# A change to a kernel

A Trainium2 kernel in raw Bass. Each change is traced through the code before it is run; then its result is given, and at the end why.

## The inputs

The reference program's inputs, by name, type and shape:

~~~text
x: float32 [50000, 96]
src: int32 [50000]
dst: int32 [50000]
edge_attr_32: float32 [50000, 32]
L0_gnn_W: float32 [96, 96]
L0_gnn_b: float32 [96]
L1_gnn_W1_msg: float32 [96, 96]
L1_gnn_W1_edge: float32 [32, 96]
L1_gnn_W1_root: float32 [96, 96]
L1_gnn_b1: float32 [96]
L1_gnn_W2_msg: float32 [96, 96]
L1_gnn_W2_edge: float32 [32, 96]
L1_gnn_W2_root: float32 [96, 96]
L1_gnn_b2: float32 [96]
L2_gnn_W: float32 [96, 96]
L2_gnn_b: float32 [96]
L3_gnn_W: float32 [96, 96]
L3_gnn_att_src: float32 [96]
L3_gnn_att_dst: float32 [96]
L3_gnn_bias: float32 [96]
~~~

## The kernel

This version passes the check below. Parts that the changes do not touch are left out, as marked.

~~~python
import numpy as np
import concourse.bass as bass
from concourse import mybir
from contextlib import ExitStack
F32 = mybir.dt.float32
I32 = mybir.dt.int32
F16 = mybir.dt.float16
ALU = mybir.AluOpType
ACT = mybir.ActivationFunctionType
D = 96
DE = 32
# ... lines 12 to 17 stand in the diff
EP = NP
NCH = (K + Q - 1) // Q
FIX = K
TR = EP + 128
YW = D + 2
COUNT, ROW = D, D + 1
# ... lines 24 to 29 stand in the diff
LEAK_ATT = 0.2
assert N_NODES == N_EDGES and (NCH - 1) * Q < K <= NCH * Q and K < 1 << BITS
class Kept:
    pass
class Stage(ExitStack):
    def __init__(self, nc):
        super().__init__()
        self.nc, self.sems = nc, []
    def sem(self, name):
        self.sems.append(self.enter_context(self.nc.semaphore(name)))
        return self.sems[-1]
def tiles(c):
    return min(Q, K - c * Q) if c < NCH else 1
def cols(c):
    first = c * Q if c < NCH else FIX
    return slice(first, first + tiles(c))
# ... lines 46 to 49 left out
STARTS = [b * Q for b in range(NCH - 1)] + [NCH * Q - 8, NCH * Q - 4, NCH * Q - 2, K, K + 1]
NL = len(STARTS) - 2
def width(c):
    return STARTS[c + 1] - STARTS[c]
def span(c):
    return slice(STARTS[c], STARTS[c + 1])
def part_of(table, c):
    if c < NL:
        return table[0:EP, :].rearrange("(p k) d -> p k d", p=128)[:, span(c), :]
    return table[EP:TR, :].rearrange("(p k) d -> p k d", k=1)
def place(G, c):
    slot, first = STARTS[c] // Q % G.shape[1], STARTS[c] % Q
    return G[:, slot, first:first + width(c), :]
# ... lines 63 to 75 stand in the diff
    return [step] if 0 <= step < NL else [NL] if step == NL + late else []
def kept_in(s, slots):
    return sum(STARTS[c] // Q % slots == s for c in range(NL))
def rounds(n, s, of):
    return (n - s + of - 1) // of
# ... lines 81 to 84 left out
    for first, last in zip(firsts, lasts):
# ... lines 86 to 102 left out
def norm_stats(dve, tile_of, n, st, mv, u, done):
# ... lines 104 to 108 left out
    last.then_inc(done, 1)
def norm_shift(dve, mv, rstd, shift, u, n, done):
    dve.scalar_tensor_tensor(shift[:, u, 0:n], mv[:, u, 0:n, 0], -1.0, rstd[:, u, 0:n],
                             ALU.mult, ALU.mult).then_inc(done, 1)
# ... lines 113 to 117 left out
def segment_kernel(nc, x, src_k, dst_ext, dst_before, starts, edge_k, W0, b0, W1m, W1e, W1r, b1, W2m, W2e, W2r, b2,
                   Wg, bg, Wa, att, ba, out):
    ctx = ExitStack()
    with ctx:
        def sb(name, shape, dt=F32):
            return ctx.enter_context(nc.sbuf_tensor(name, shape, dt))
        def sem(name):
            return ctx.enter_context(nc.semaphore(name))
        dram = lambda name, shape: nc.dram_tensor(name, shape, F32).ap()
        xs = dram("xs", (NP, YW))
        t1, r1 = dram("t1", (TR, D)), dram("r1", (TR, D))
        t2, r2 = dram("t2", (TR, D)), dram("r2", (TR, D))
        t3 = dram("t3", (TR, 2 * D))
# ... lines 131 to 136 stand in the diff
        k.ident = sb("ident", [128, 128])
        k.before = sb("before", [128, 128])
        k.iota_lo = sb("iota_lo", [128, KP], F16)
        k.iota_hi = sb("iota_hi", [128, 128], F16)
        k.pid = sb("pid", [128, 1])
# ... lines 142 to 144 left out
        k.src = sb("src", [128, K], I32)
        k.nidx = sb("nidx", [128, K + 1], I32)
        k.dstf = sb("dstf", [128, K])
        k.next_same = sb("next_same", [128, K])
        k.dead = sb("dead", [128, K])
# ... lines 150 to 152 left out
        k.carry_from = sb("carry_from", [128, 128])
        k.carry_into = sb("carry_into", [128, 128])
        k.through = sb("through", [D, 128])
# ... lines 156 to 167 stand in the diff
        layer1(nc, k, fourth, third, "b", t2, r2, h1b, edge_k, W2e, (t3,), None)
        k.own = sb("own", [128, K + 1, 2])
        third.close()
# ... lines 171 to 177 stand in the diff
        def sb(name, shape, dt=F32):
            return ctx.enter_context(nc.sbuf_tensor("nu_" + name, shape, dt))
        def ps(name):
            return ctx.enter_context(nc.psum_tensor("nu_" + name, [128, 512], F32))
        def sem(name):
            return stage.sem("nu_" + name)
# ... lines 184 to 192 left out
        lo = sb("lo", [128, K])
        t = sb("t", [128, K])
        ti = sb("ti", [128, K], I32)
# ... lines 196 to 199 left out
        hot_lo = sb("hot_lo", [128, 2, Q, KP], F16)
        hot_hi = sb("hot_hi", [128, 2, Q, 128], F16)
        half_all = sb("half_all", [128, 1])
        nid = sb("nid", [128, K])
        summed = sb("summed", [128, K])
        zero_nodes = sb("zero_nodes", [128, K])
# ... lines 206 to 211 stand in the diff
        consts = sem("consts")
        zeroed = sem("zeroed")
# ... lines 214 to 218 left out
        tallied = sem("tallied")
        padded = sem("padded")
        start_known = sem("start_known")
        row_sums = sem("row_sums")
        row_offs = sem("row_offs")
# ... lines 224 to 229 stand in the diff
        def _(sp):
            sp.dma_start(dcur[:, :], flat(1)).then_inc(k.dst_in, 16)
            sp.dma_start(dnext[:, :], flat(2)).then_inc(k.dst_in, 16)
# ... lines 233 to 241 stand in the diff
                      allow_small_or_imprecise_dtypes=True).then_inc(consts, 1)
            pool.iota(k.iota_hi[:, :], [[1, 128]], base=0, channel_multiplier=0,
# ... lines 244 to 246 left out
            pool.iota(k.pid[:, :], [[1, 1]], base=0, channel_multiplier=1,
# ... lines 248 to 251 left out
            pool.memset(k.ident[:, :], 0.0).then_inc(zeroed, 1)
            pool.wait_ge(zeroed, 2)
            pool.affine_select(out=k.before[:, :], in_=k.before[:, :], compare_op=ALU.is_gt, fill=0.0,
# ... lines 255 to 260 stand in the diff
            pool.indirect_dma_start(E[:, :], None, windows_of,
                                    bass.IndirectOffsetOnAxis(first_free[:, 0:1], 1)).then_inc(windows, 16)
        @block.vector
        def _(dve):
# ... lines 265 to 285 left out
            dve.tensor_scalar(from_lo[:, :], lo[:, :], -1.0, 0.5, ALU.mult, ALU.add).then_inc(keyed, 1)
# ... lines 287 to 309 left out
            for c in range(NCH):
                if c >= 2:
                    dve.wait_ge(tallied, c - 1)
# ... lines 313 to 323 left out
            dve.wait_ge(tallied, NCH)
# ... lines 325 to 345 left out
        def _(act):
            act.wait_ge(consts, 7)
            act.wait_ge(keyed, 1)
            for c in range(NCH):
                if c >= 2:
                    act.wait_ge(tallied, c - 1)
                for q in range(EXACT, tiles(c)):
                    made = act.activation(hot_lo[:, c % 2, q, :], k.iota_lo[:, :], ACT.Sign,
                                          bias=from_lo[:, c * Q + q:c * Q + q + 1])
                made.then_inc(upto_ready, 1)
        @block.tensor
        def _(pe):
# ... lines 358 to 360 left out
            for c in range(NCH):
# ... lines 362 to 366 left out
                for q in range(EXACT, tiles(c)):
                    done = pe.matmul(psU[:, 0:KP], hot_hi[:, c % 2, q, :], hot_lo[:, c % 2, q, :],
                                     start=c == 0 and q == EXACT, stop=c == NCH - 1 and q == tiles(c) - 1)
                done.then_inc(tallied, 1)
            pe.wait_ge(row_sums, 1)
            pe.matmul(psO[:, 1:2], k.before[:, :], summed[:, K - 1:K], start=True, stop=True).then_inc(row_offs, 1)
def entry(nc, k, stage, x, dst_before, starts, xs, b0):
    RING = 8
# ... lines 375 to 381 stand in the diff
            return ctx.enter_context(nc.sbuf_tensor("en_" + name, shape, dt))
        def ps(name, banks=1):
            return ctx.enter_context(nc.psum_tensor("en_" + name, [128, banks * 512], F32))
        def sem(name):
            return stage.sem("en_" + name)
        dprev = sb("dprev", [128, 1], I32)
        ends = sb("ends", [128, 2, 128], I32)
        f = sb("f", [128, K + 1])
        s_hi = sb("s_hi", [128, K])
        s_from = sb("s_from", [128, K])
        hi = sb("hi", [128, K + 1])
        lo = sb("lo", [128, K + 1])
# ... lines 394 to 416 stand in the diff
        consts = sem("consts")
        keyed = sem("keyed")
        s_signs = sem("s_signs")
        s_hot = sem("s_hot")
# ... lines 421 to 432 stand in the diff
        x_out = [sem(f"x_out{u}") for u in range(YRING)]
        placed = [k.sem(f"en_placed{s}") for s in range(RING)]
        block = ctx.enter_context(nc.Block())
        @block.sync
        def _(sp):
            sp.dma_start(dprev[:, :], dst_before).then_inc(loaded, 16)
            sp.dma_start(ends[:, 0, :], starts[0:1, :].to_broadcast([128, 128])).then_inc(loaded, 16)
            sp.dma_start(ends[:, 1, :], starts[1:2, :].to_broadcast([128, 128])).then_inc(loaded, 16)
            sp.dma_start(b0r[:, :], b0.to_broadcast([128, D])).then_inc(loaded, 16)
            def load(c):
                u = c % YRING
                if c >= YRING:
                    sp.wait_ge(x_out[u], 16 * (c // YRING))
                sp.dma_start(y[:, u, 0:tiles(c), 0:D], rows(x, c)).then_inc(x_in[u], 16)
            for c in range(YRING - 1):
                load(c)
            for c in range(NCH):
                sp.wait_ge(scaled, c + 1)
                sp.wait_ge(headed, c + 1)
                sp.dma_start(rows(xs, c), y[:, c % YRING, 0:tiles(c), :]).then_inc(x_out[c % YRING], 16)
                if c + YRING - 1 < NCH:
                    load(c + YRING - 1)
            for u in range(YRING):
                sp.wait_ge(x_out[u], 16 * rounds(NCH, u, YRING))
        @block.gpsimd
        def _(pool):
            pool.memset(after[:, :], 1.0).then_inc(consts, 1)
# ... lines 460 to 466 stand in the diff
                    pool.wait_ge(s_tallied, NHOT)
                    pool.wait_ge(tallied, NHOT + 1)
                for q in range(tiles(c)):
                    at = cols(c).start + q
                    pool.indirect_dma_start(k.O[:, at, :], None, x,
                                            bass.IndirectOffsetOnAxis(k.nidx[:, at:at + 1], 0))\
# ... lines 473 to 478 stand in the diff
            dve.drain()
# ... lines 480 to 485 stand in the diff
            dve.tensor_tensor(k.cont[:, 1:K], k.dstf[:, 1:K], k.dstf[:, 0:K - 1], ALU.is_equal)
            dve.memset(k.cont[:, 0:1], 0.0)
# ... lines 488 to 497 left out
            dve.tensor_tensor(k.dead[:, :], f[:, 0:K], t[:, 0:K], ALU.mult)
            dve.drain()
            dve.tensor_tensor(k.lastok[:, :], t[:, 0:K], k.dead[:, :], ALU.subtract)
            dve.scalar_tensor_tensor(hi[:, 0:K], k.dead[:, :], 1.0, k.iota_lo[:, 0:K], ALU.mult, ALU.mult,
                                     accum_out=dcol[:, :])
# ... lines 503 to 508 stand in the diff
            dve.drain()
            dve.scalar_tensor_tensor(hi[:, 0:K], hi[:, 0:K], 1.0, row[:, :], ALU.add, ALU.mult)
            dve.scalar_tensor_tensor(hi[:, FIX:FIX + 1], hi[:, FIX:FIX + 1], 1.0, k.has_dead[:, :],
# ... lines 512 to 515 left out
            for c in range(NHOT + 1):
                u, n = c % 2, hots(c)
                at = slice(hot_at(c), hot_at(c) + n)
                alike = lambda keys: (iota_hi.unsqueeze(1).to_broadcast([128, n, 128]),
                                      keys[:, at].unsqueeze(2).to_broadcast([128, n, 128]), ALU.is_equal)
                if c < NHOT:
                    if c >= 2:
                        dve.wait_ge(s_tallied, c - 1)
                    dve.tensor_tensor(hot_s_hi[:, u, 0:n, :], *alike(s_hi)).then_inc(s_hot, 1)
                if c >= 2:
# ... lines 526 to 566 stand in the diff
            dve.scalar_tensor_tensor(k.carry_into[:, :], ends[:, 1, :], k.dstf[:, 0:1], after[:, :],
                                     ALU.is_equal, ALU.mult)
            dve.memset(shifted[:, 0:1], 0.0)
            dve.tensor_tensor(shifted[:, 1:128], ends[0:D, 1, 0:127], ends[0:D, 0, 1:128], ALU.is_equal)
            dve.tensor_tensor(k.through[:, :], ends[0:D, 0, :], ends[0:D, 1, :], ALU.is_equal)
            dve.drain()
# ... lines 573 to 582 stand in the diff
            for c in range(NHOT + 1):
                u, n = c % 2, hots(c)
                if c < NHOT:
                    if c >= 2:
                        act.wait_ge(s_tallied, c - 1)
                    for q in range(n):
                        made = act.activation(hot_s_lo[:, u, q, :], k.iota_lo[:, :], ACT.Sign,
                                              bias=s_from[:, c * HOT + q:c * HOT + q + 1])
                    made.then_inc(s_signs, 1)
# ... lines 592 to 607 stand in the diff
                u, n = c % 2, hots(c)
# ... lines 609 to 628 stand in the diff
    with ctx:
        def sb(name, shape, dt=F32):
            return ctx.enter_context(nc.sbuf_tensor("l0_" + name, shape, dt))
        def ps(name, banks):
            return ctx.enter_context(nc.psum_tensor("l0_" + name, [128, banks * 512], F32))
# ... lines 634 to 639 stand in the diff
        inv = sb("inv", [128, 4, Q])
        st = sb("st", [128, Q, 6])
# ... lines 642 to 647 left out
        psS, psX, psN, psP = ps("psS", 1), ps("psX", 1), ps("psN", 2), ps("psP", 4)
        N = psN[:, :].rearrange("p (q d) -> p q d", q=Q)
# ... lines 650 to 656 stand in the diff
        chained = sem("chained")
        carried = sem("carried")
        counted = sem("counted")
        turned_s = sem("turned_s")
# ... lines 661 to 664 left out
        rooted = sem("rooted")
# ... lines 666 to 675 left out
        block = ctx.enter_context(nc.Block())
        @block.sync
        def _(sp):
            clear(sp, old.sems)
            sp.dma_start(w0[:, :], W0).then_inc(weights, 16)
# ... lines 681 to 687 stand in the diff
                c = t - 2
                if c >= 0:
                    u, n = c % 2, width(c)
                    sp.wait_ge(taken, c + 1)
                    sp.dma_start(part_of(t1, c), tr_out[:, u, 0:n, 0:D]).then_inc(stored[u], 16)
                    sp.dma_start(part_of(r1, c), tr_out[:, u, 0:n, D:2 * D]).then_inc(stored[u], 16)
            for u in range(2):
# ... lines 695 to 701 stand in the diff
                    pool.wait_ge(counted, c - SLOTS + 1)
                    pool.wait_ge(chained, c - SLOTS + 2)
                    pool.wait_ge(kept[s], 16 * (c // SLOTS))
                for q in range(width(c)):
                    at = STARTS[c] + q
                    pool.indirect_dma_start(tile(c)[:, q, :], None, xs,
                                            bass.IndirectOffsetOnAxis(k.src[:, at:at + 1], 0))\
                        .then_inc(gathered.of(c), 16)
            for s in range(SLOTS):
                pool.wait_ge(kept[s], 16 * kept_in(s, SLOTS))
            pool.indirect_dma_start(F[:, 0, :], None, hist, bass.IndirectOffsetOnAxis(k.hrow[:, 0:1], 0))\
                .then_inc(headed, 16)
        @block.vector
# ... lines 715 to 724 stand in the diff
                    if at:
                        before = S[:, q - 1, 0:ROW] if q else tile(c - 1)[:, width(c - 1) - 1, 0:ROW]
                        done = dve.scalar_tensor_tensor(S[:, q, 0:ROW], before, k.cont[:, at:at + 1],
                                                        S[:, q, 0:ROW], ALU.mult, ALU.add)
                        if q < width(c) - 1:
                            dve.drain()
                done.then_inc(chained, 1)
            def close():
                dve.wait_ge(carried, 1)
                dve.wait_ge(headed, 16)
# ... lines 735 to 740 stand in the diff
                if c < NL:
                    dve.tensor_tensor(v, v, k.lastok[:, span(c)], ALU.mult)
                    dve.drain()
                dve.wait_ge(mixed, c + 1)
                for q in range(n):
                    at = STARTS[c] + q
# ... lines 747 to 751 left out
            def factors(c):
                u, n = c % 2, width(c)
                dve.wait_ge(rooted, c + 1)
# ... lines 755 to 757 left out
            for t in range(LAST + 1):
                if t < NL:
                    chain(t)
                if 1 <= t < NL + 2:
                    join(t - 1)
# ... lines 763 to 768 stand in the diff
                act.wait_ge(chained, c + 1)
                if c >= 4:
                    act.wait_ge(joined, c - 3)
                act.activation(inv[:, c % 4, 0:width(c)], tile(c)[:, :, COUNT], ACT.Sqrt).then_inc(counted, 1)
            def root(c):
                u, n = c % 2, width(c)
                act.wait_ge(measured, c + 1)
                act.activation(rstd[:, u, 0:n], mv[:, u, 0:n, 1], ACT.Sqrt, bias=k.eps[:, :]).then_inc(rooted, 1)
# ... lines 777 to 780 left out
            def copy(c, i, psum, to, turned, multiplied, copied):
                part = parts(c)[i]
                lanes = slice(part[0] * 128, (part[-1] + 1) * 128)
                act.wait_ge(turned, fours(c) + i + 1)
                if c >= 2:
                    act.wait_ge(multiplied, c - 1)
                act.activation(to[0:D, c % 2, lanes], psum[0:D, 0:len(part) * 128], ACT.Copy).then_inc(copied, 1)
            def take(c):
# ... lines 789 to 798 left out
                else:
                    act.activation(tr_out[:, u, 0, :], P[:, 0, 0:2 * D], ACT.Copy).then_inc(taken, 1)
            act.wait_ge(ready, 1)
            for t in range(LAST + 1):
# ... lines 803 to 814 left out
                if t == NL + 1:
                    copy(NL, 0, psS, sT, turned_s, mixed, copied_s)
                    count(NL)
                    root(NL)
                    apply(NL)
# ... lines 820 to 826 stand in the diff
                    pe.wait_ge(copied, fours(c) + i)
                turn(pe, psum, lambda q: tile_of(part[q]), len(part), k.ident).then_inc(turned, 1)
            def turn_s(c, i):
                pe.wait_ge(chained, c + 1)
                turn_half(c, i, psS, lambda q: tile(c)[:, q, 0:D], copied_s, turned_s)
# ... lines 832 to 834 left out
            def mix(c):
                pe.wait_ge(copied_s, fours(c + 1))
# ... lines 837 to 841 left out
            def multiply(c):
                pe.wait_ge(copied_x, fours(c + 1))
# ... lines 844 to 865 left out
def layer1(nc, k, stage, old, name, table, root_rows, hist, edge_k, We, to, node):
    first = name == "a"
    SLOTS = 4
    HELD = 3
    ctx = ExitStack()
    with ctx:
        def sb(tag, shape, dt=F32):
            return ctx.enter_context(nc.sbuf_tensor(f"l1{name}_{tag}", shape, dt))
        def ps(tag, banks):
            return ctx.enter_context(nc.psum_tensor(f"l1{name}_{tag}", [128, banks * 512], F32))
        def sem(tag):
            return stage.sem(f"l1{name}_{tag}")
# ... lines 878 to 884 left out
        if first:
# ... lines 886 to 889 left out
            psT, psP = ps("psT", 2), ps("psP", 4)
# ... lines 891 to 902 left out
        weights = sem("weights")
        ready = sem("ready")
        gathered = Landed(k, f"l1{name}", SLOTS)
        kept = [sem(f"kept{s}") for s in range(SLOTS)]
# ... lines 907 to 912 left out
        chained = sem("chained")
# ... lines 914 to 918 left out
        if first:
            turned, copied, multiplied = sem("turned"), sem("copied"), sem("multiplied")
            taken_t, taken_r = sem("taken_t"), sem("taken_r")
        else:
            measured, rooted, factored, normed = sem("measured"), sem("rooted"), sem("factored"), sem("normed")
            relued, exped, weighted = sem("relued"), sem("exped"), sem("weighted")
        tile = lambda c: place(G, c) if c < NL else F[:, :, :]
        V = lambda c: E[STARTS[c] // Q % WAYS][:, STARTS[c] % Q:STARTS[c] % Q + width(c), 0:D]
        LAST = NL + 1
        block = ctx.enter_context(nc.Block())
        @block.sync
        def _(sp):
            clear(sp, old.sems)
            sp.dma_start(we[:, :], We).then_inc(weights, 16)
            if first:
                Wm, Wr, b = node
                sp.dma_start(w[0:D, 0:D], Wm).then_inc(weights, 16)
                sp.dma_start(w[0:D, D:2 * D], Wr).then_inc(weights, 16)
                sp.dma_start(w[D:D + 1, D:2 * D], b).then_inc(weights, 16)
            def load(c):
# ... lines 939 to 942 left out
                if c >= HELD:
                    sp.wait_ge(turned if first else joined, c - HELD + 1)
# ... lines 945 to 955 left out
            def keep(h):
                sp.wait_ge(chained, h + 1)
                sp.dma_start(part_of(hist, h), tile(h)).then_inc(kept[STARTS[h] // Q % SLOTS], 16)
# ... lines 959 to 991 left out
        def _(dve):
# ... lines 993 to 996 left out
            def chain(c):
                S = tile(c)
                by = S if first else V(c)
# ... lines 1000 to 1009 left out
                for q in range(width(c)):
                    at = STARTS[c] + q
                    if at:
                        before = S[:, q - 1, :] if q else tile(c - 1)[:, width(c - 1) - 1, :]
                        done = dve.scalar_tensor_tensor(S[:, q, :], before, k.restart[:, at:at + 1], by[:, q, :],
# ... lines 1015 to 1125 left out
        def _(pe):
            pe.wait_ge(weights, 64 if first else 16)
            pe.wait_ge(ready, 1)
            def edges(c):
# ... lines 1130 to 1136 left out
                for a in range(0, width(c), 4):
# ... lines 1138 to 1142 left out
                    for i in range(n):
                        part = edge[:, at // 4, (at % 4 + i) * 128:(at % 4 + i + 1) * 128]
# ... lines 1145 to 1174 left out
def layer2(nc, k, stage, old, table, hist, t4, Wg, bg, Wa, att, ba):
    SLOTS = 3
    W2 = 2 * D
    ctx = ExitStack()
    with ctx:
        def sb(name, shape, dt=F32):
            return ctx.enter_context(nc.sbuf_tensor("l2_" + name, shape, dt))
        def ps(name, banks):
            return ctx.enter_context(nc.psum_tensor("l2_" + name, [128, banks * 512], F32))
        def sem(name):
            return stage.sem("l2_" + name)
# ... lines 1186 to 1201 left out
        psT, psX, psN, psP = ps("psT", 2), ps("psX", 2), ps("psN", 2), ps("psP", 2)
# ... lines 1203 to 1210 left out
        weights = sem("weights")
# ... lines 1212 to 1214 left out
        gathered = Landed(k, "l2", SLOTS)
        kept = [sem(f"kept{s}") for s in range(SLOTS)]
        headed = k.sem("l2_headed")
        chained = sem("chained")
# ... lines 1219 to 1227 left out
        rooted = sem("rooted")
# ... lines 1229 to 1237 left out
        LATE = 0
        LAST = NL + LATE + 6
        block = ctx.enter_context(nc.Block())
# ... lines 1241 to 1276 left out
        def _(dve):
# ... lines 1278 to 1284 left out
            def chain(c):
                S = tile(c)
                dve.wait_ge(gathered.of(c), gathered.by(c))
                dve.drain()
                for q in range(width(c)):
                    at = STARTS[c] + q
                    if at:
                        before = S[:, q - 1, :] if q else tile(c - 1)[:, width(c - 1) - 1, :]
                        done = dve.scalar_tensor_tensor(S[:, q, :], before, k.cont[:, at:at + 1], S[:, q, :],
# ... lines 1294 to 1444 left out
def layer3(nc, k, stage, t4, hist, out):
    SLOTS = 4
# ... lines 1447 to 1449 left out
    with ctx:
        def sb(name, shape, dt=F32):
            return ctx.enter_context(nc.sbuf_tensor("l3_" + name, shape, dt))
        def ps(name):
            return ctx.enter_context(nc.psum_tensor("l3_" + name, [128, 512], F32))
        def sem(name):
            return stage.sem("l3_" + name)
# ... lines 1457 to 1485 left out
        gathered = Landed(k, "l3", SLOTS)
        kept = [sem(f"kept{s}") for s in range(SLOTS)]
# ... lines 1488 to 1492 left out
        scaled = sem("scaled")
        exped = sem("exped")
        chained = sem("chained")
# ... lines 1496 to 1499 left out
        turned = sem("turned")
# ... lines 1501 to 1508 left out
        rooted = sem("rooted")
# ... lines 1510 to 1514 left out
        block = ctx.enter_context(nc.Block())
# ... lines 1516 to 1562 left out
        def _(dve):
# ... lines 1564 to 1579 left out
            def score(c):
                u, at, n = c % 2, STARTS[c], width(c)
                S = tile(c)
# ... lines 1583 to 1607 left out
            def chain(c):
                S, u = tile(c), c % 2
                dve.wait_ge(scaled, c + 1)
                for q in range(width(c)):
                    if c or q:
                        before = S[:, q - 1, 0:W3] if q else tile(c - 1)[:, width(c - 1) - 1, 0:W3]
                        done = dve.scalar_tensor_tensor(S[:, q, 0:W3], before, ex[:, u, 0, q:q + 1], S[:, q, 0:W3],
# ... lines 1615 to 1756 left out
def kernel(**inputs):
# ... lines 1758 to 1761 left out
    def put(name, array):
        arrays[name] = np.ascontiguousarray(array)
        return nc.dram_tensor(name, arrays[name].shape, mybir.dt.from_np(arrays[name].dtype),
                              kind="ExternalInput").ap()
    src, dst = (np.concatenate([np.asarray(inputs[name]), np.full(EP - N_EDGES, N_NODES, np.int32)])
# ... lines 1767 to 1770 left out
    dst_ext = np.concatenate([np.full(1, -1, np.int32), dst, np.full(1, NP, np.int32)])
    starts = np.stack([dst.reshape(128, K)[:, 0], dst.reshape(128, K)[:, K - 1]])
    attr = np.concatenate([np.asarray(inputs["edge_attr_32"]), np.zeros((EP - N_EDGES, DE), np.float32)])
    weights = {}
# ... lines 1775 to 1778 left out
        weights[name] = a.reshape(1, D) if a.ndim == 1 else a
# ... lines 1780 to 1788 left out
~~~

## The check

Each version is built for the chip and then run in the instruction-level simulator with its race detector on. The run must end, and the outputs must be finite and agree with the reference within bounds. A version can fail by a data race, a semaphore race, a deadlock, NaN or inf, wrong values, a read of memory that it has not written, or a refusal by the build. The simulator fills memory that was never written with NaN and refuses most reads of bytes that still belong to an earlier tile. The race detector takes semaphore waits and drains, with what follows from them, as order. Queue order serves between TensorE's matmuls and transposes, except in the row-tile case below; on another engine it does not order a compute instruction's write after an earlier compute instruction's read, whatever the distance. It also counts as data races, when nothing orders them, two engines on one PSUM bank and 32-partition quadrant, reads included; two matmuls from different row tiles of one tiling mode into one bank and quadrant; and two Pool instructions in which different Q7 cores both read or both write the same 16 partitions, the cores being counted from each operand's start partition. A wait on an engine's compute instruction covers its earlier compute instructions. Most reads of SBUF or PSUM bytes last written under another tensor's name are refused, padding included.

## Change 1, to the kernel above

~~~diff
--- before.py
+++ after.py
@@ -12,6 +12,8 @@
 Q = 8
 N_NODES = 50000
 N_EDGES = 50000
+RAW = 8
+LATE = 43
 K = 391
 KP = K + K % 2
 NP = 128 * K
@@ -24,6 +26,7 @@
 BITS = 9
 BIG = 1.0e38
 FAR = 1 << 20
+WHOLE = 1.5 * (1 << 23)
 LN_EPS = 1e-5
 MSG_EPS = 1e-7
 LEAK = 0.01
@@ -63,13 +66,14 @@
 def fours(c):
     return sum((width(i) + 3) // 4 for i in range(c))
 class Landed:
-    def __init__(self, k, name, slots):
+    def __init__(self, k, name, slots, first=0):
+        self.first = first
         self.slots = [k.sem(f"{name}_gathered{s}") for s in range(slots)]
         self.late = [k.sem(f"{name}_late{c}") for c in range(NCH, NL)]
     def of(self, c):
         return self.slots[c % len(self.slots)] if c < NCH else self.late[c - NCH]
     def by(self, c):
-        return 16 * (c // len(self.slots) * Q + width(c)) if c < NCH else 16 * width(c)
+        return 16 * ((c - self.first) // len(self.slots) * Q + width(c)) if c < NCH else 16 * width(c)
 def entering(step):
     return range(NCH - 1, NL) if step == NCH - 1 else range(step, min(step + 1, NCH - 1))
 def due(step, late):
@@ -131,6 +135,7 @@
         t4 = dram("t4", (TR, D + 2))
         h0, h1, h2, h3 = (dram(f"h{i}", (EP, w)) for i, w in enumerate((YW, D, 2 * D, YW)))
         h1b = dram("h1b", (EP, D))
+        xraw = dram("xraw", (128 * RAW * Q, D))
         k = Kept()
         k.sem = sem
         first, second, third, fourth, fifth = (ctx.enter_context(Stage(nc)) for _ in range(5))
@@ -156,12 +161,13 @@
         k.has_dead = sb("has_dead", [128, 1])
         k.no_carry = sb("no_carry", [128, 1])
         k.hrow = sb("hrow", [128, 1], I32)
+        k.raw_factor = sb("raw_factor", [128, RAW * Q])
         k.dst_in = sem("dst_in")
         k.src_in = sem("src_in")
-        numbering(nc, k, first, src_k, dst_ext)
+        numbering(nc, k, first, src_k, dst_ext, x, xraw)
         k.O = sb("O", [128, K + 1, D])
         entry(nc, k, first, x, dst_before, starts, xs, b0)
-        layer0(nc, k, second, first, xs, h0, t1, r1, W0, W1m, W1r, b1)
+        layer0(nc, k, second, first, x, xraw, xs, h0, t1, r1, W0, b0, W1m, W1r, b1)
         first.close()
         layer1(nc, k, third, second, "a", t1, r1, h1, edge_k, W1e, (t2, r2), (W2m, W2r, b2))
         second.close()
@@ -171,7 +177,7 @@
         layer2(nc, k, fifth, fourth, t3, h2, t4, Wg, bg, Wa, att, ba)
         fourth.close()
         layer3(nc, k, fifth, t4, h3, out)
-def numbering(nc, k, stage, src_k, dst_ext):
+def numbering(nc, k, stage, src_k, dst_ext, x, xraw):
     EXACT = 3
     ctx = ExitStack()
     with ctx:
@@ -206,6 +212,7 @@
         fp = sb("fp", [128, 1])
         first_free = sb("first_free", [128, 1], I32)
         E = sb("E", [128, K])
+        raw = sb("raw", [128, RAW, Q, D])
         psC, psU, psO = ps("psC"), ps("psU"), ps("psO")
         table = nc.dram_tensor("nu_table", (NP + K, 1), F32).ap()
         windows_of = table[0:NP, :].rearrange("(p k) d -> p (k d)", p=128)
@@ -224,6 +231,9 @@
         listed = sem("listed")
         in_table = sem("in_table")
         windows = k.sem("nu_windows")
+        raw_in = [k.sem(f"nu_raw_in{h}") for h in range(2)]
+        raw_out = sem("raw_out")
+        raw_half = lambda h: range(h * RAW // 2, (h + 1) * RAW // 2)
         block = ctx.enter_context(nc.Block())
         flat = lambda at: dst_ext[at:at + EP].rearrange("(p j) -> p j", p=128)
         @block.sync
@@ -233,9 +243,14 @@
             sp.dma_start(k.src[:, :], src_k).then_inc(k.src_in, 16)
             sp.wait_ge(consts, 3)
             sp.dma_start(table[NP:NP + K, :].rearrange("(p k) d -> p (k d)", p=1), nid[0:1, :]).then_inc(padded, 16)
-            sp.wait_ge(k.src_in, 16)
+            raw_rows = xraw.rearrange("(p c q) d -> p c q d", p=128, q=Q)
+            for h in range(2):
+                part = slice(raw_half(h)[0], raw_half(h)[-1] + 1)
+                sp.wait_ge(raw_in[h], 16 * Q * len(raw_half(h)))
+                sp.dma_start(raw_rows[:, part, :, :], raw[:, part, :, :]).then_inc(raw_out, 16)
             sp.wait_ge(listed, 1)
             sp.dma_start(table[0:NP, :].rearrange("(p k) d -> p (k d)", p=128), zero_nodes[:, :]).then_inc(in_table, 16)
+            sp.wait_ge(raw_out, 32)
         @block.gpsimd
         def _(pool):
             pool.iota(k.iota_lo[:, :], [[1, KP]], base=0, channel_multiplier=0,
@@ -255,6 +270,14 @@
                                base=0, pattern=[[1, 128]], channel_multiplier=-1).then_inc(consts, 1)
             pool.affine_select(out=k.ident[:, :], in_=k.ident[:, :], compare_op=ALU.not_equal, fill=1.0,
                                base=0, pattern=[[-1, 128]], channel_multiplier=1).then_inc(consts, 1)
+            pool.wait_ge(k.src_in, 16)
+            for h in range(2):
+                for c in raw_half(h):
+                    for q in range(Q):
+                        at = c * Q + q
+                        pool.indirect_dma_start(raw[:, c, q, :], None, x,
+                                                bass.IndirectOffsetOnAxis(k.src[:, at:at + 1], 0))\
+                            .then_inc(raw_in[h], 16)
             pool.wait_ge(start_known, 1)
             pool.wait_ge(padded, 16)
             pool.wait_ge(in_table, 16)
@@ -375,7 +398,10 @@
     HOT = 4
     NHOT = (K + HOT - 1) // HOT
     YRING = 4
-    HELD_BACK = NCH - 7
+    HELD_BACK = 36
+    TILES = RAW * Q
+    GROUPS = TILES // HOT
+    LOOKS = 3
     ctx = ExitStack()
     with ctx:
         def sb(name, shape, dt=F32):
@@ -394,23 +420,32 @@
         t = sb("t", [128, K + 1])
         ti = sb("ti", [128, K + 1], I32)
         dcol = sb("dcol", [128, 1])
+        pid_1 = sb("pid_1", [128, 1])
         after = sb("after", [128, 128])
         shifted = sb("shifted", [D, 128])
         row = sb("row", [128, K])
         inv_out = sb("inv_out", [128, K])
         b0r = sb("b0r", [128, D])
+        ident_16 = sb("ident_16", [128, 128], F16)
+        s_lo = sb("s_lo", [128, TILES])
+        found = sb("found", [128, 2, TILES])
+        picked = sb("picked", [128, KP], F16)
+        table = sb("table", [128, 2, 2, KP], F16)
+        low_bits = sb("low_bits", [128, K], I32)
         y = sb("y", [128, YRING, Q, YW])
-        spare = k.O[:, HELD_BACK * Q:K, :].rearrange("p a b -> p (a b)")
+        spare = k.O[:, HELD_BACK * Q:LATE * Q, :].rearrange("p a b -> p (a b)")
+        turned_hi = k.O[:, LATE * Q:K, :].rearrange("p a b -> p (a b)")[:, 0:TILES * 64].bitcast(F16)
         halves = lambda at, n: spare[:, at // 2:(at + n) // 2].bitcast(F16)
         width = 2 * HOT * KP
         hots = lambda c: min(HOT, K - c * HOT) if c < NHOT else 1
         hot_at = lambda c: c * HOT if c < NHOT else FIX
         hot_s_lo = halves(0, width).rearrange("p (u q j) -> p u q j", u=2, q=HOT)
         hot_lo = halves(width, width).rearrange("p (u q j) -> p u q j", u=2, q=HOT)
-        hot_s_hi, hot_hi, hot_hi_p, hot_hi_k = (
+        hot_s_hi, hot_hi, hot_hi_p = (
             halves(2 * width + i * 2 * HOT * 128, 2 * HOT * 128).rearrange("p (u q j) -> p u q j", u=2, q=HOT)
-            for i in range(4))
-        psS, psA, psB, psI, psC = ps("psS"), ps("psA"), ps("psB"), ps("psI"), ps("psC")
+            for i in range(3))
+        psS, psA, psB, psI, psC, psT = ps("psS"), ps("psA"), ps("psB"), ps("psI"), ps("psC"), ps("psT")
+        psL = [ps("psL0"), ps("psL1")]
         iota_lo, iota_hi = psI[:, 0:KP // 2].bitcast(F16), psI[:, KP // 2:KP // 2 + 64].bitcast(F16)
         factor, b0p = psC[:, 0:K], psC[:, K:K + D]
         loaded = sem("loaded")
@@ -421,12 +456,18 @@
         s_tallied = sem("s_tallied")
         hot = sem("hot")
         weighted_p = sem("weighted_p")
-        weighted_k = sem("weighted_k")
+        weighted_lo = sem("weighted_lo")
         tallied = sem("tallied")
+        ident_ready = sem("ident_ready")
+        src_turned = sem("src_turned")
+        src_copied = sem("src_copied")
+        tabled = sem("tabled")
+        spread = sem("spread")
+        looked = sem("looked")
+        raw_rooted = sem("raw_rooted")
         floored = sem("floored")
         rooted = sem("rooted")
         placed_rows = sem("placed_rows")
-        copied_b = sem("copied_b")
         x_in = [sem(f"x_in{u}") for u in range(YRING)]
         scaled = sem("scaled")
         headed = sem("headed")
@@ -460,7 +501,7 @@
             pool.wait_ge(consts, 1)
             pool.affine_select(out=after[:, :], in_=after[:, :], compare_op=ALU.is_gt, fill=0.0,
                                base=0, pattern=[[-1, 128]], channel_multiplier=1).then_inc(consts, 1)
-            for c in range(NCH + 1):
+            for c in range(LATE):
                 if c >= RING:
                     pool.wait_ge(placed[c % RING], 128 * (c // RING))
                 if c == HELD_BACK:
@@ -473,6 +514,8 @@
                         .then_inc(placed[c % RING], 16)
         @block.vector
         def _(dve):
+            dve.tensor_copy(ident_16[:, :], k.ident[:, :]).then_inc(ident_ready, 1)
+            dve.memset(table[:, :, :, :], 0.0)
             dve.tensor_copy(psI[:, 0:KP // 2], k.iota_lo[:, :].bitcast(F32))
             dve.tensor_copy(psI[:, KP // 2:KP // 2 + 64], k.iota_hi[:, :].bitcast(F32))
             dve.tensor_copy(f[:, 0:K], k.src[:, :])
@@ -480,6 +523,7 @@
             split(dve, f[:, 0:K], s_hi[:, :], lo[:, 0:K], t[:, 0:K], ti[:, 0:K])
             dve.drain()
             dve.tensor_scalar(s_from[:, :], lo[:, 0:K], -1.0, 0.5, ALU.mult, ALU.add).then_inc(keyed, 1)
+            dve.tensor_copy(s_lo[:, :], lo[:, 0:TILES])
             dve.wait_ge(loaded, 64)
             dve.wait_ge(consts, 2)
             dve.tensor_tensor(k.no_carry[:, :], k.dstf[:, 0:1], dprev[:, :], ALU.is_equal)
@@ -503,6 +547,7 @@
             dve.scalar_tensor_tensor(lo[:, 0:K], k.dead[:, :], 1.0, k.dead[:, :], ALU.mult, ALU.mult,
                                      accum_out=k.has_dead[:, :])
             dve.tensor_scalar(row[:, :], k.dead[:, :], -1.0, 1.0, ALU.mult, ALU.add)
+            dve.tensor_scalar(pid_1[:, :], k.pid[:, :], 1.0, None, ALU.add)
             dve.tensor_copy(f[:, :], k.nidx[:, :])
             dve.drain()
             split(dve, f[:, :], hi[:, :], lo[:, :], t[:, :], ti[:, :])
@@ -526,41 +571,24 @@
                     dve.wait_ge(tallied, c - 1)
                 dve.tensor_tensor(hot_hi[:, u, 0:n, :], *alike(hi)).then_inc(hot, 1)
                 for q in range(n):
-                    dve.tensor_scalar(hot_lo[:, u, q, :], iota_lo, lo[:, at.start + q:at.start + q + 1],
-                                      None, ALU.is_equal)
-                dve.drain()
-                column = iota_lo if c < NHOT else k.pid
-                at = at if c < NHOT else slice(0, 1)
-                dve.tensor_tensor(hot_hi_k[:, u, 0:n, :], hot_hi[:, u, 0:n, :],
-                                  column[:, at].unsqueeze(2).to_broadcast([128, n, 128]), ALU.mult)\
-                   .then_inc(weighted_k, 1)
+                    weight = float(c * HOT + q + 1) if c < NHOT else pid_1[:, 0:1]
+                    made = dve.tensor_scalar(hot_lo[:, u, q, :], iota_lo, lo[:, at.start + q:at.start + q + 1],
+                                             weight, ALU.is_equal, ALU.mult)
+                made.then_inc(weighted_lo, 1)
+            def write_table(i, values):
+                dve.tensor_copy(ti[:, 0:K], values)
+                dve.drain()
+                dve.tensor_scalar(low_bits[:, :], ti[:, 0:K], 255, None, ALU.bitwise_and)
+                dve.drain()
+                dve.tensor_copy(table[:, i, 1, 0:K], low_bits[:, :])
+                dve.tensor_tensor(table[:, i, 0, 0:K], values, low_bits[:, :], ALU.subtract).then_inc(tabled, 1)
+            def look(n):
+                i, tile = n // TILES, n % TILES
+                dve.wait_ge(spread, n + 1)
+                dve.scalar_tensor_tensor(picked[:, 0:K], iota_lo[:, 0:K], s_lo[:, tile:tile + 1], psL[n % 2][:, 0:K],
+                                         ALU.is_equal, ALU.mult, accum_out=found[:, i, tile:tile + 1])\
+                   .then_inc(looked, 1)
             dve.memset(y[:, :, :, COUNT:COUNT + 1], 1.0)
-            dve.wait_ge(s_tallied, NHOT)
-            dve.tensor_copy(t[:, 0:K], psS[:, 0:K])
-            dve.drain()
-            dve.tensor_tensor(inv_out[:, 1:K], t[:, 1:K], t[:, 0:K - 1], ALU.subtract)
-            dve.tensor_tensor(inv_out[:, 0:1], t[:, 0:1], t[:, K - 1:K], ALU.add)
-            dve.drain()
-            dve.tensor_scalar(inv_out[:, :], inv_out[:, :], 0.5, 1.0, ALU.mult, ALU.max).then_inc(floored, 1)
-            dve.wait_ge(rooted, 1)
-            dve.reciprocal(factor, inv_out[:, :])
-            dve.tensor_copy(b0p, b0r[:, :])
-            dve.wait_ge(tallied, NHOT + 1)
-            dve.wait_ge(copied_b, 1)
-            dve.drain()
-            dve.scalar_tensor_tensor(row[:, :], psA[:, 0:K], float(K), row[:, :], ALU.mult, ALU.add)\
-               .then_inc(placed_rows, 1)
-            for c in range(NCH + 1):
-                if c < NCH:
-                    u = c % YRING
-                    dve.wait_ge(x_in[u], 16 * (c // YRING + 1))
-                    n = tiles(c)
-                    dve.tensor_tensor(y[:, u, 0:n, 0:D], y[:, u, 0:n, 0:D],
-                                      factor[:, cols(c)].unsqueeze(2).to_broadcast([128, n, D]),
-                                      ALU.mult).then_inc(scaled, 1)
-                dve.wait_ge(placed[c % RING], 128 * (c // RING) + 16 * tiles(c))
-                dve.tensor_tensor(k.O[:, cols(c), :], k.O[:, cols(c), :],
-                                  b0p.unsqueeze(1).to_broadcast([128, tiles(c), D]), ALU.add)
             dve.tensor_tensor(k.hrow[:, :], dcol[:, :], k.pid_k[:, :], ALU.add)
             dve.scalar_tensor_tensor(k.carry_from[:, :], ends[:, 0, :], k.dstf[:, K - 1:K], k.before[:, :],
                                      ALU.is_equal, ALU.mult)
@@ -573,10 +601,47 @@
             dve.tensor_tensor(k.through[:, :], k.through[:, :], shifted[:, :], ALU.mult)
             dve.drain()
             dve.tensor_scalar(k.through[:, :], k.through[:, :], -1.0, BIG, ALU.add, ALU.mult)
-            dve.tensor_scalar(t[:, FIX:FIX + 1], k.has_dead[:, :], -1.0, 1.0, ALU.mult, ALU.add)
-            dve.tensor_copy(t[:, 0:K], k.dead[:, :])
-            dve.drain()
-            dve.scalar_tensor_tensor(k.nidx[:, :], t[:, :], float(FAR), f[:, :], ALU.mult, ALU.add)
+            dve.wait_ge(s_tallied, NHOT)
+            dve.tensor_copy(t[:, 0:K], psS[:, 0:K])
+            dve.drain()
+            dve.tensor_tensor(inv_out[:, 1:K], t[:, 1:K], t[:, 0:K - 1], ALU.subtract)
+            dve.tensor_tensor(inv_out[:, 0:1], t[:, 0:1], t[:, K - 1:K], ALU.add)
+            dve.drain()
+            dve.tensor_scalar(s_hi[:, :], inv_out[:, :], 0.5, 1.0, ALU.mult, ALU.max).then_inc(floored, 1)
+            dve.drain()
+            write_table(0, s_hi[:, :])
+            dve.wait_ge(rooted, 1)
+            dve.reciprocal(factor, inv_out[:, :])
+            dve.tensor_copy(b0p, b0r[:, :])
+            dve.wait_ge(tallied, NHOT + 1)
+            dve.reciprocal(t[:, 0:K], psB[:, 0:K])
+            dve.drain()
+            dve.tensor_tensor(t[:, 0:K], t[:, 0:K], psA[:, 0:K], ALU.mult)
+            dve.drain()
+            dve.tensor_scalar(t[:, 0:K], t[:, 0:K], WHOLE, None, ALU.add)
+            dve.drain()
+            dve.tensor_scalar(t[:, 0:K], t[:, 0:K], -WHOLE, None, ALU.add)
+            dve.drain()
+            dve.tensor_scalar(t[:, 0:K], t[:, 0:K], float(K), -1.0, ALU.mult, ALU.add)
+            dve.drain()
+            dve.tensor_tensor(row[:, :], t[:, 0:K], psB[:, 0:K], ALU.add).then_inc(placed_rows, 1)
+            dve.drain()
+            write_table(1, row[:, :])
+            for c in range(NCH):
+                u, n = c % YRING, tiles(c)
+                dve.wait_ge(x_in[u], 16 * (c // YRING + 1))
+                dve.tensor_tensor(y[:, u, 0:n, 0:D], y[:, u, 0:n, 0:D],
+                                  factor[:, cols(c)].unsqueeze(2).to_broadcast([128, n, D]),
+                                  ALU.mult).then_inc(scaled, 1)
+                for i in range(c * LOOKS, min((c + 1) * LOOKS, 2 * TILES)):
+                    look(i)
+                if c < LATE:
+                    dve.wait_ge(placed[c % RING], 128 * (c // RING) + 16 * tiles(c))
+                    dve.tensor_tensor(k.O[:, cols(c), :], k.O[:, cols(c), :],
+                                      b0p.unsqueeze(1).to_broadcast([128, tiles(c), D]), ALU.add)
+            dve.wait_ge(raw_rooted, 1)
+            dve.reciprocal(k.raw_factor[:, :], found[:, 0, :])
+            dve.tensor_copy(k.src[:, 0:TILES], found[:, 1, :])
         @block.scalar
         def _(act):
             act.wait_ge(keyed, 1)
@@ -592,16 +657,21 @@
                 act.wait_ge(hot, c + 1)
                 act.activation(hot_hi_p[:, u, 0:n, :], hot_hi[:, u, 0:n, :], ACT.Copy,
                                scale=k.pid[:, :] if c < NHOT else 128.0).then_inc(weighted_p, 1)
+                if c < GROUPS:
+                    act.wait_ge(src_turned, c + 1)
+                    act.activation(turned_hi[:, c * HOT * 128:(c + 1) * HOT * 128], psT[:, :], ACT.Copy)\
+                       .then_inc(src_copied, 1)
             act.wait_ge(floored, 1)
-            act.activation(inv_out[:, :], inv_out[:, :], ACT.Sqrt).then_inc(rooted, 1)
-            act.wait_ge(tallied, NHOT + 1)
-            act.activation(row[:, :], psB[:, 0:K], ACT.Copy).then_inc(copied_b, 1)
+            act.activation(inv_out[:, :], s_hi[:, :], ACT.Sqrt).then_inc(rooted, 1)
             act.wait_ge(placed_rows, 1)
             for c in range(NCH):
                 u = c % YRING
                 if c >= YRING:
                     act.wait_ge(x_out[u], 16 * (c // YRING))
                 act.activation(y[:, u, 0:tiles(c), ROW], row[:, cols(c)], ACT.Copy).then_inc(headed, 1)
+                if c == TILES // LOOKS + 4:
+                    act.wait_ge(looked, TILES)
+                    act.activation(found[:, 0, :], found[:, 0, :], ACT.Sqrt).then_inc(raw_rooted, 1)
         @block.tensor
         def _(pe):
             for c in range(NHOT + 1):
@@ -609,20 +679,40 @@
                 first, final = c == 0, c == NHOT
                 if c < NHOT:
                     pe.wait_ge(s_hot, c + 1)
+                    if c < GROUPS:
+                        if c == 0:
+                            pe.wait_ge(ident_ready, 1)
+                        else:
+                            pe.wait_ge(src_copied, c)
+                        for q in range(n):
+                            turned = pe.matmul(psT[:, q * 128:(q + 1) * 128], hot_s_hi[:, u, q, :], ident_16[:, :],
+                                               start=True, stop=True)
+                        turned.then_inc(src_turned, 1)
                     pe.wait_ge(s_signs, c + 1)
                     for q in range(n):
                         done = pe.matmul(psS[:, 0:KP], hot_s_hi[:, u, q, :], hot_s_lo[:, u, q, :],
                                          start=c + q == 0, stop=c * HOT + q == K - 1)
                     done.then_inc(s_tallied, 1)
                 pe.wait_ge(weighted_p, c + 1)
-                pe.wait_ge(weighted_k, c + 1)
+                pe.wait_ge(weighted_lo, c + 1)
                 for q in range(n):
                     pe.matmul(psA[:, 0:KP], hot_hi_p[:, u, q, :], hot_lo[:, u, q, :], start=first and q == 0, stop=final)
                 for q in range(n):
-                    done = pe.matmul(psB[:, 0:KP], hot_hi_k[:, u, q, :], hot_lo[:, u, q, :],
+                    done = pe.matmul(psB[:, 0:KP], hot_hi[:, u, q, :], hot_lo[:, u, q, :],
                                      start=first and q == 0, stop=final)
                 done.then_inc(tallied, 1)
-def layer0(nc, k, stage, old, xs, hist, t1, r1, W0, Wm, Wr, b):
+            pe.wait_ge(src_copied, GROUPS)
+            for i in range(2 * TILES):
+                if i % TILES == 0:
+                    pe.wait_ge(tabled, i // TILES + 1)
+                if i >= 2:
+                    pe.wait_ge(looked, i - 1)
+                tile = i % TILES
+                for part in range(2):
+                    done = pe.matmul(psL[i % 2][:, 0:KP], turned_hi[:, tile * 128:(tile + 1) * 128],
+                                     table[:, i // TILES, part, :], start=part == 0, stop=part == 1)
+                done.then_inc(spread, 1)
+def layer0(nc, k, stage, old, x, xraw, xs, hist, t1, r1, W0, b0, Wm, Wr, b):
     SLOTS = 4
     HALF = Q // 2
     ctx = ExitStack()
@@ -634,6 +724,8 @@
         def sem(name):
             return stage.sem("l0_" + name)
         w0 = sb("w0", [D, D])
+        b0r = sb("b0r", [128, D])
+        no_head = sb("no_head", [128, 1])
         w = sb("w", [D + 1, 2 * D])
         G = sb("G", [128, SLOTS, Q, YW])
         F = sb("F", [128, 1, YW])
@@ -650,7 +742,9 @@
         P = psP[:, :].rearrange("p (b d) -> p b d", b=4)
         sums = psN[:, 512:512 + ROW]
         weights = sem("weights")
-        gathered = Landed(k, "l0", SLOTS)
+        gathered = Landed(k, "l0", SLOTS, RAW)
+        raw_in = [sem(f"raw_in{s}") for s in range(SLOTS)]
+        placed = [k.sem(f"l0_placed{c}") for c in range(LATE, NCH + 1)]
         kept = [sem(f"kept{s}") for s in range(SLOTS)]
         headed = k.sem("l0_headed")
         ready = sem("ready")
@@ -681,7 +775,21 @@
             sp.dma_start(w[0:D, 0:D], Wm).then_inc(weights, 16)
             sp.dma_start(w[0:D, D:2 * D], Wr).then_inc(weights, 16)
             sp.dma_start(w[D:D + 1, D:2 * D], b).then_inc(weights, 16)
+            sp.dma_start(b0r[:, :], b0.to_broadcast([128, D])).then_inc(weights, 16)
+            raw_rows = xraw.rearrange("(p c q) d -> p c q d", p=128, q=Q)
+            def load_raw(c):
+                s = c % SLOTS
+                if c >= SLOTS:
+                    sp.wait_ge(turned_s, fours(c - SLOTS + 1))
+                    sp.wait_ge(counted, c - SLOTS + 1)
+                    sp.wait_ge(chained, c - SLOTS + 2)
+                    sp.wait_ge(kept[s], 16 * (c // SLOTS))
+                sp.dma_start(tile(c)[:, :, 0:D], raw_rows[:, c, :, :]).then_inc(raw_in[s], 16)
+            for c in range(SLOTS):
+                load_raw(c)
             for t in range(LAST + 1):
+                if t >= 2 and t + 2 < RAW:
+                    load_raw(t + 2)
                 for h in range(NCH, NL) if t == NCH else range(t, min(t + 1, NCH)):
                     sp.wait_ge(chained, h + 1)
                     sp.dma_start(part_of(hist, h), tile(h)).then_inc(kept[STARTS[h] // Q % SLOTS], 16)
@@ -695,7 +803,13 @@
                 sp.wait_ge(stored[u], 32 * rounds(NL + 1, u, 2))
         @block.gpsimd
         def _(pool):
-            for c in range(NL):
+            for c in range(LATE, NCH + 1):
+                for q in range(tiles(c)):
+                    at = cols(c).start + q
+                    pool.indirect_dma_start(k.O[:, at, :], None, x,
+                                            bass.IndirectOffsetOnAxis(k.nidx[:, at:at + 1], 0))\
+                        .then_inc(placed[c - LATE], 16)
+            for c in range(RAW, NL):
                 s = c % SLOTS
                 if SLOTS <= c < NCH:
                     pool.wait_ge(turned_s, fours(c - SLOTS + 1))
@@ -715,10 +829,17 @@
         def _(dve):
             dve.memset(w[D:D + 1, 0:D], 0.0)
             dve.memset(xT[D:D + 1, :, :], 1.0).then_inc(ready, 1)
+            dve.wait_ge(weights, 80)
             def chain(c):
-                dve.wait_ge(gathered.of(c), gathered.by(c))
                 S = tile(c)
-                dve.tensor_copy(k.src[:, span(c)], S[:, :, ROW])
+                if c < RAW:
+                    dve.wait_ge(raw_in[c % SLOTS], 16 * (c // SLOTS + 1))
+                    dve.memset(S[:, :, COUNT:COUNT + 1], 1.0)
+                    dve.tensor_tensor(S[:, :, 0:D], S[:, :, 0:D],
+                                      k.raw_factor[:, span(c)].unsqueeze(2).to_broadcast([128, Q, D]), ALU.mult)
+                else:
+                    dve.wait_ge(gathered.of(c), gathered.by(c))
+                    dve.tensor_copy(k.src[:, span(c)], S[:, :, ROW])
                 dve.drain()
                 for q in range(width(c)):
                     at = STARTS[c] + q
@@ -735,6 +856,11 @@
                 dve.tensor_tensor(F[:, 0, 0:ROW], F[:, 0, 0:ROW], sums, ALU.add).then_inc(chained, 1)
             def join(c):
                 u, n, v = c % 2, width(c), inv[:, c % 4, 0:width(c)]
+                block = STARTS[c] // Q if c < NL else NCH
+                if block >= LATE and (c == NL or STARTS[c] % Q == 0):
+                    dve.wait_ge(placed[block - LATE], 16 * tiles(block))
+                    dve.tensor_tensor(k.O[:, cols(block), :], k.O[:, cols(block), :],
+                                      b0r.unsqueeze(1).to_broadcast([128, tiles(block), D]), ALU.add)
                 dve.wait_ge(counted, c + 1)
                 dve.reciprocal(v, v)
                 dve.drain()
@@ -763,6 +889,10 @@
                     factors(t - 1)
                 if t == NL:
                     close()
+            dve.tensor_scalar(no_head[:, :], k.has_dead[:, :], -float(FAR), float(FAR), ALU.mult, ALU.add)
+            dve.scalar_tensor_tensor(k.nidx[:, 0:K], k.dead[:, :], float(FAR), k.nidx[:, 0:K], ALU.mult, ALU.add)
+            dve.drain()
+            dve.tensor_tensor(k.nidx[:, FIX:FIX + 1], no_head[:, :], k.nidx[:, FIX:FIX + 1], ALU.add)
         @block.scalar
         def _(act):
             def count(c):
@@ -820,7 +950,7 @@
         @block.tensor
         def _(pe):
             pe.wait_ge(ready, 1)
-            pe.wait_ge(weights, 64)
+            pe.wait_ge(weights, 80)
             def turn_half(c, i, psum, tile_of, copied, turned):
                 part = parts(c)[i]
                 if c + i:
~~~

### Trace

1. Hunks in order.
- Constants `RAW = 8`, `LATE = 43`, `WHOLE`. `Landed` gets `first`.
- DRAM `xraw`; persistent `raw_factor`; new arguments.
- numbering: SBUF `raw`, semaphores `raw_in` and `raw_out`. SP's `src_in` wait moves to Pool, which gathers 64 columns of `x` rows.
- entry: `HELD_BACK = 36`. New `pid_1, ident_16, s_lo, found, picked, table, low_bits`. `turned_hi` lies in `k.O[:, 344:391]`, and `hot_hi_k` is gone. Banks `psT, psL0, psL1` and new semaphores appear.
- entry queues: the Pool loop is cut to 43. `hot_lo` carries weights, and row recovery goes by division. `write_table`/`look` are added, and the `nidx` rewrite leaves. ACT copies `psT` and takes a Sqrt of `found`. PE gets turns and spreads.
- layer0: `b0r`, `no_head`, `raw_in`, `placed`. SP gets `load_raw`, Pool the late `k.O` gathers, and `chain` a raw branch. `join` adds `b0r`, the `nidx` rewrite lands here, and the weights wait is 80.

2. Numbers: NCH = 49, NL = 51, TILES = 64, GROUPS = 16, NHOT = 98, KP = 392. `STARTS[48..51]` = 384, 388, 390, 391. For `Landed(first=8)`, c=8 gives 16·8 and c=12 gives 16·16. c=48 gives 16·(10·8+4), and slot 0 received c=8,12,…,44 (ten times 8) plus 4. These agree.

3. numbering. Can SP and Pool block each other? Pool waits `src_in` 16, issues 64 gathers, then waits `in_table`. SP waits `raw_in[h]` for 16·8·4 = 512, which 32 gathers supply, and later writes `in_table`. There is no cycle. `sp.wait_ge(raw_out, 32)` lands `xraw` before the block ends.

4. entry space. Hot areas need 2·3136 + 3·1024 = 9344 halves, or 4672 words; `spare` has 56·96 = 5376. `turned_hi` needs 4096 of 47·96 = 4512. PSUM: psS, psA, psB, psI, psC, psT, psL0, psL1 fill exactly eight banks. Pool stops at column 343, so it never reaches `turned_hi`; columns 288 up stay behind `pool.wait_ge(tallied, NHOT + 1)`.

5. psT loop. PE at c=1 waits `src_copied` 1; ACT at c=0 copies after `src_turned` 1. ACT's earlier waits in that iteration need only DVE's `hot`. The middle trip c=8 is alike. c=15 is the last and fills `turned_hi` to 16·512 = 8192. Four `start=True` matmuls share a bank on disjoint columns; none accumulates, so cleared bits do no harm.

6. Row recovery. psB = column+1 and psA = p·(column+1); the fix group gives 128·(pid+1) and pid+1. The quotient rounds to p, and p·391 − 1 + column + 1 is the row. fp16 holds weights to 391 exactly. `table` holds multiples of 256 below 65504 and low bytes, both exact. Drains stand between each write and its dependent read, and before `s_hi`, `ti`, `t` and `low_bits` are rewritten.

7. `look`. PE at i waits `looked` i−1, so a psL bank is free before its second use. Looks finish at c=42 (126, 127). Is `found[:, 1, :]` ordered before the last `tensor_copy`? `raw_rooted` covers only the first 64. However, DVE at c=48 waits `x_in` from `load(48)`, which SP issues after `sp.wait_ge(scaled, 46)`; that wait covers c=42. ACT's `looked` 64 at c=25 is met by DVE's c=21, whose load follows SP's c=18. No cycle.

8. Operands of `look`: `iota_lo[:, 0:K]` and `psL[n % 2][:, 0:K]`. Here `iota_lo` is `psI[...].bitcast(F16)`, so both tensor inputs lie in PSUM. The Trainium skill's PSUM page says VectorE may take at most one tensor input from PSUM, with the second read as zeros and no error reported. This is illegal on the chip. A builder that tests it would refuse; a simulator that models it would make `found` zero and the reciprocal infinite. Whether either does so is not shown.

9. layer0 raw loads. `load_raw(4)` at t=2 waits `turned_s` fours(1) = 2, `counted` 1, `chained` 2, `kept[0]` 16. The keep of h=0 was issued at t=0, so it is met; c=7 at t=5 is alike.

10. What do raw tiles contain? `sp.dma_start(tile(c)[:, :, 0:D], raw_rows[:, c, :, :])` writes columns 0–95. `dve.memset(S[:, :, COUNT:COUNT + 1], 1.0)` writes column 96. The scan writes `S[:, q, 0:ROW]`, that is 0–96. Column 97, ROW, was formerly filled by the `xs` gather; Pool now starts at `range(RAW, NL)`, so tiles 0–7 never receive it, and `chain` no longer reads it for them.

11. Does anything still read ROW there? SP at t=0: `sp.wait_ge(chained, h + 1)` and `sp.dma_start(part_of(hist, h), tile(h))`. `hist` is h0 of shape (EP, YW), so `tile(0)` is stored at its full 98 columns. G `[128, SLOTS, Q, YW]` is fresh in layer0, and slots 0–3 hold only raw tiles at that point. The printed start of the DVE body memsets only `w` and `xT`. The left-out layer0 lines sit inside shown functions with other targets. So 128·8 words of column 97 are read unwritten under the name `l0_G`, in storage possibly left by entry's tensors. Nothing printed closes it.

12. Remaining layer0 places. `join` waits `placed` for blocks 43–48 at c=43..48 (`STARTS[c] % Q == 0`) and 49 at c=NL; tiles(48) = 7 gives 112. The drain after `reciprocal(v, v)` orders the `b0r` addition before its use. The `nidx` rewrite follows those waits, so Pool's late gathers have finished. `weights` gets five DMAs, 80.

13. Weighing. The certain fault is the first history store of layer0, reading G's ROW column that no one wrote; it occurs on every schedule. Step 8's operand pair comes earlier, yet the known behaviour is silent, so a refusal is only possible. The forecast is a read of unwritten or stale memory, with a build refusal second.

Verdict before the run: it reads memory that it has not written, or goes out of bounds (chance of passing: 6 in 100).

### Result

The version was refused by the build.

~~~text
AssertionError: scalar_tensor_tensor: in0 and in1 cannot both be in PSUM; an instruction reads at most one non-scalar input from PSUM (copy one to SBUF first)
  line 169, in segment_kernel: entry(nc, k, first, x, dst_before, starts, xs, b0)
  line 515, in entry: @block.vector
  line 637, in _: look(i)
  line 588, in look: dve.scalar_tensor_tensor(picked[:, 0:K], iota_lo[:, 0:K], s_lo[:, tile:tile + 1], psL[n % 2][:, 0:K],
~~~

## Trying a fix

Step 8 found it: in line 588, `iota_lo` is a view of `psI`, and `psL[n % 2]` is a bank too. SBUF `k.iota_lo` holds the same values. Step 11's unwritten `ROW` column is closed as well, and `join` calls `unsqueeze` on the bare tensor `b0r`, which needs `[:, :]`.

~~~diff
--- before.py
+++ after.py
@@ -586,5 +586,5 @@
                 i, tile = n // TILES, n % TILES
                 dve.wait_ge(spread, n + 1)
-                dve.scalar_tensor_tensor(picked[:, 0:K], iota_lo[:, 0:K], s_lo[:, tile:tile + 1], psL[n % 2][:, 0:K],
+                dve.scalar_tensor_tensor(picked[:, 0:K], k.iota_lo[:, 0:K], s_lo[:, tile:tile + 1], psL[n % 2][:, 0:K],
                                          ALU.is_equal, ALU.mult, accum_out=found[:, i, tile:tile + 1])\
                    .then_inc(looked, 1)
@@ -835,5 +835,5 @@
                 if c < RAW:
                     dve.wait_ge(raw_in[c % SLOTS], 16 * (c // SLOTS + 1))
-                    dve.memset(S[:, :, COUNT:COUNT + 1], 1.0)
+                    dve.memset(S[:, :, COUNT:YW], 1.0)
                     dve.tensor_tensor(S[:, :, 0:D], S[:, :, 0:D],
                                       k.raw_factor[:, span(c)].unsqueeze(2).to_broadcast([128, Q, D]), ALU.mult)
@@ -861,5 +861,5 @@
                     dve.wait_ge(placed[block - LATE], 16 * tiles(block))
                     dve.tensor_tensor(k.O[:, cols(block), :], k.O[:, cols(block), :],
-                                      b0r.unsqueeze(1).to_broadcast([128, tiles(block), D]), ALU.add)
+                                      b0r[:, :].unsqueeze(1).to_broadcast([128, tiles(block), D]), ALU.add)
                 dve.wait_ge(counted, c + 1)
                 dve.reciprocal(v, v)
~~~

`look` now has one PSUM input, and `k.iota_lo` stays unchanged since numbering. The wider memset fills columns 96 and 97 before `chained` lets SP store 98 columns, and `b0r[:, :]` is an access pattern that can be broadcast. No space or semaphore is added. The remaining risk is a fault hidden so far: an ordering in layer0's new queues, or the accumulated values passing through an F16 `picked`. Chance of passing: 77 in 100.

The patched version failed with a data race.

~~~text
RaceCondition: Single-core race (core 0)
WRITE(en_picked) without proper synchronization with prior op WRITE(en_picked) which is DVE instruction #932, but this WRITE is only synchronized with DVE instructions through #928.
Prior Instruction I-3698 : DVE TensorScalarPtr wait:S[en_spread]>=1 out=[dt.float16@en_picked_set:[[392, 128], [1, 391]], dt.float32@en_found_set:[[128, 128], [1, 1]]] in=[dt.float16@iota_lo_set:[[392, 128], [1, 391]], dt.float32@en_s_lo_set:[[64, 128], [1, 1]], dt.float32@en_psL0_set:[[512, 128], [1, 391]]] op0=AluOpType.is_equal reverse0=False op1=AluOpType.mult reverse1=False apply_transpose=False is_tensor_scalar_addr=False is_scalar_tensor_tensor=True is_tensor_tensor_scan=False negate_second_output=False  update:S[en_looked]++1
[cut]
~~~

### A second try, on top of the first

The first try's cause held: the PSUM refusal is gone, and a fault it hid now shows. The message, whose later part is cut, gives two writes of `picked`: the prior one is DVE #932, a `look` reading `psL0` after `en_spread` 1, hence `look(0)`. The later write is ordered only through #928. It is likely `look(1)`: `look(0)` and `look(1)` both write all of `picked[:, 0:K]`, and `wait_ge(spread, 2)` does not help. PE starts matmul pair 1 without any `looked` wait, since that begins at `i >= 2`, and then asks only for `i - 1`. Thus the wait in `look(n)` covers `look(n - 2)` at best. The change introduced this function. A repair must order neighbouring looks or give them different buffers. A drain inside `look` covers all 128 calls; two buffers would also do, but take more SBUF.

~~~diff
--- before.py
+++ after.py
@@ -586,4 +586,5 @@
                 i, tile = n // TILES, n % TILES
                 dve.wait_ge(spread, n + 1)
+                dve.drain()
                 dve.scalar_tensor_tensor(picked[:, 0:K], k.iota_lo[:, 0:K], s_lo[:, tile:tile + 1], psL[n % 2][:, 0:K],
                                          ALU.is_equal, ALU.mult, accum_out=found[:, i, tile:tile + 1])\
~~~

Each look now starts after the previous write of `picked` has finished. A drain needs no other engine, so it adds no deadlock, semaphore or space. `found` columns are distinct, and its last reader is ordered through `scaled`, `x_in` and `raw_rooted`. Left open are layer0's new queues, which have built but not been reached in the run, and the precision of sums accumulated beside an F16 output. Chance of passing: 77 in 100.

The patched version passed the check.

The run confirms that the four edits together pass; the patched version was not run on a chip. The drain cures the race by ordering neighbouring looks. The first try's run had shown only that the operand edit clears the refusal. The wider memset and the `b0r[:, :]` edit were not tested alone, so the need for either is not proven. The passing values settle the doubt about the F16 `picked`.

## Why change 1 failed

The rule is one tensor input from PSUM for a VectorE instruction. The builder's assertion states it, and so does the Trainium skill's page on PSUM, which adds that pointer scalars do not count; `s_lo` is one. Before the change the PSUM iotas obeyed it: `alike` pairs `iota_hi` with `keys` in SBUF, and the `hot_lo` line took `iota_lo` with pointer scalars only.

The race had a second rule. On the Vector engine, program order alone does not order two writes of one buffer for the race detector; a drain or a semaphore wait has to stand between them. `look` had a wait for its input, PE had one for the free bank, and there was none for the scratch output. That nothing reads `picked` does not exempt it, because the second write is itself checked against the first.

On a chip. The build refuses this version, so no program exists and nothing reaches a chip.

The trace in hindsight. Step 8 reached the cause, quoting both operands and the limit of one PSUM input, and then discounted it: "Whether either does so is not shown." The check lists a refusal by the build among the ways to fail. Step 13 then ranked a read at run time above it, calling the refusal "only possible". A refusal comes before any run, so the illegal operand pair should have come first.

Step 7 followed `psL` and `found` through `look` and passed over its third buffer, `picked`. Its own count, "PE at i waits `looked` i−1", shows that neighbouring looks are not ordered by the waits. The first try overlooked the same buffer except for its precision.

Steps 10 and 11 concern a separate place, column 97 of the raw tiles. The patched version writes `COUNT:YW` there. What that gap alone would have caused was not run.

To carry over. When a change adds a two-tensor VectorE instruction, follow each operand's name back to its allocation, through local aliases and bitcasts. If both tensor inputs are in PSUM, forecast the build's refusal ahead of any fault at run time. Then check every output, a discarded one included, for the drain or wait that orders it after the previous write, and after any earlier read, of the same buffer.
